# A change to a kernel

A Trainium2 kernel in raw Bass. Each change is traced through the code before it is run; then its result is given, and at the end why.

## The inputs

From the reference program:

~~~python
kernel_name = 'mk_decoder_preln_d2_seqx_r8_85d0f6'
~~~

The reference program's inputs, by name, type and shape:

~~~text
x: float32 [4, 256, 256]
ctx_512: float32 [4, 256, 64]
mask_SxS2_bk1: bool [256, 256]
mask_BxS2_bf0: bool [4, 256]
L0_attn_Wq: float32 [3, 256, 256]
L0_attn_Wk: float32 [3, 256, 256]
L0_attn_Wv: float32 [3, 256, 256]
L0_attn_fc_w: float32 [256, 256]
L0_attn_fc_b: float32 [256]
L0_xattn_W_k: float32 [64, 64]
L0_xattn_b_k: float32 [64]
L0_xattn_ln_gamma: float32 [256]
L0_xattn_ln_beta: float32 [256]
L0_ffn_W_up: float32 [16, 448, 256]
L0_ffn_W_gate: float32 [16, 448, 256]
L0_ffn_W_down: float32 [16, 256, 448]
L0_ffn_gate_inp: float32 [16, 256]
L1_attn_Wq: float32 [256, 256]
L1_attn_Wk: float32 [256, 256]
L1_attn_Wv: float32 [256, 256]
L1_attn_Wb: float32 [256, 16]
L1_attn_bb: float32 [16]
L1_attn_Wo: float32 [256, 256]
L1_xattn_Wq: float32 [64, 64]
L1_xattn_bq: float32 [64]
L1_xattn_Wk: float32 [64, 64]
L1_xattn_bk: float32 [64]
L1_ffn_gate_w: float32 [256, 64]
L1_ffn_gate_proj: float32 [64, 256, 96]
L1_ffn_up_proj: float32 [64, 256, 96]
L1_ffn_down_proj: float32 [64, 96, 256]
~~~

## The kernel

This version passes the check below. Parts that the changes do not touch are left out, as marked.

~~~python
from contextlib import ExitStack
import numpy as np
import concourse.bass as bass
from concourse import mybir
F32 = mybir.dt.float32
F32R = mybir.dt.float32r
BF16 = mybir.dt.bfloat16
F16 = mybir.dt.float16
I32 = mybir.dt.int32
U8 = mybir.dt.uint8
ALU = mybir.AluOpType
ACT = mybir.ActivationFunctionType
AX = mybir.AxisListType
P = 128
B, S, C = 4, 256, 256
TOKENS = B * S
TILES = TOKENS // P
TPB = S // P
KC = C // P
DC = 64
# ... lines 21 to 51 left out
def rsqrt(dve, link, out, v, t):
    link(dve.tensor_scalar(t.bitcast(I32), v.bitcast(I32), 1, None, ALU.logical_shift_right))
    link(dve.tensor_scalar(out.bitcast(I32), t.bitcast(I32), -1.0, float(0x5F3759DF), ALU.mult, ALU.add))
    for _ in range(3):
        link(dve.scalar_tensor_tensor(out=t, in0=out, scalar=-0.5, in1=out, op0=ALU.mult, op1=ALU.mult))
        link(dve.tensor_tensor(t, t, v, ALU.mult))
        link(dve.scalar_tensor_tensor(out=out, in0=t, scalar=1.5, in1=out, op0=ALU.add, op1=ALU.mult))
def split_matmul(pe, out, stationary, moving, start, stop):
    for n, (a, b) in enumerate(PASSES):
        last = pe.matmul(out, stationary[a], moving[b], start=start and n == 0, stop=stop and n == 2,
                         skip_group_check=True)
    return last
def prologue(nc, k, io, norm):
    sem = lambda name: stage_semaphore(nc, k, name)
    with ExitStack() as own:
        tmp = lambda name, shape, dt: own.enter_context(nc.sbuf_tensor(name, shape, dt))
        ctx_t = tmp("ctx_t", [DC + 1, TOKENS], F32)
        wkv = tmp("wkv", [DC + 1, DC], F32)
        wqx = tmp("wqx", [DC + 1, DC], F32)
        wkx = tmp("wkx", [DC + 1, DC], F32)
# ... lines 72 to 83 left out
        with nc.Block() as block:
            @block.sync
            def _(sp):
                sp.dma_start(ctx_t[0:DC, :], io["ctx_t"]).then_inc(loaded_ctx, 16)
                for tile, w, bias in ((wkv, io["x0_wt"], io["x0_b"]), (wqx, io["x1_wqt"], io["x1_bq"]),
                                      (wkx, io["x1_wkt"], io["x1_bk"])):
                    sp.dma_start(tile[0:DC, :], w).then_inc(loaded_ctx, 16)
                    sp.dma_start(tile[DC:DC + 1, :], bias.rearrange("(a n) -> a n", a=1)).then_inc(loaded_ctx, 16)
# ... lines 92 to 103 left out
            def _(pe):
                pe.wait_ge(loaded_ctx, 16 * 7)
                pe.wait_ge(ones_set, 1)
                for n, (kind, i) in enumerate(jobs):
# ... lines 108 to 116 left out
                    if kind in (KVT, QX, KX):
                        w = {KVT: wkv, QX: wqx, KX: wkx}[kind]
                        last = pe.matmul(bank[0:DC, :], w[:], ctx_t[:, i * 512:(i + 1) * 512], start=True, stop=True)
                    elif kind == KV:
                        for t in range(TILES):
                            last = pe.matmul(bank[:, t * DC:(t + 1) * DC], ctx_t[:, t * P:(t + 1) * P], wkv[:],
# ... lines 123 to 135 left out
            def _(act):
                for n, (kind, i) in enumerate(jobs):
                    bank = k.ps[:, n % 8, :]
                    act.wait_ge(product, n + 1)
                    if kind in (KVT, QX, KX):
                        out = {KVT: k.kv_t, QX: q_x, KX: k_x}[kind]
                        act.activation(out[:, i * 512:(i + 1) * 512], bank[0:DC, :], ACT.Copy).then_inc(high_out, 1)
                    elif kind == KV:
                        act.activation(k.kv[:].rearrange("p t d -> p (t d)"), bank, ACT.Copy).then_inc(high_out, 1)
# ... lines 145 to 152 left out
            def _(dve):
                dve.memset(k.one[:], 1.0)
                dve.memset(ctx_t[DC:DC + 1, :], 1.0).then_inc(ones_set, 1)
# ... lines 156 to 167 left out
def norm_tensors(nc, k, scope, whole=True):
    k.norms += 1
    k.xn = scope.enter_context(nc.sbuf_tensor(f"xn_{k.norms}", [P, TILES, C], F32))
    k.xt = [scope.enter_context(nc.sbuf_tensor(f"xt{s}_{k.norms}", [P, KC, TOKENS], F32R)) for s in range(2)]
    k.xt_whole = scope.enter_context(nc.sbuf_tensor(f"xt_whole_{k.norms}", [P, KC, TOKENS], F32)) if whole else None
class LayerNorm:
    def __init__(self, nc, k, name):
        sem = lambda what: stage_semaphore(nc, k, f"{name}_{what}")
        self.k = k
        self.stats, self.step, self.normed = sem("stats"), sem("step"), sem("normed")
        self.turned, self.high_out, self.low_out = sem("turned"), sem("high"), sem("low")
    def normalise(self, dve, arrivals=None):
# ... lines 180 to 182 left out
        for i in range(TILES):
            if arrivals is not None and i % TPB == 0:
                dve.wait_ge(arrivals[i // TPB], 16)
# ... lines 186 to 190 left out
        link(dve.tensor_scalar(k.ln_v[:], mv[:, :, 1], LN_EPS, None, ALU.add))
# ... lines 192 to 195 left out
    def split_low(self, dve):
        k, high_out, low_out = self.k, self.high_out, self.low_out
        for i in range(TILES):
            dve.wait_ge(high_out, i + 1)
            dve.tensor_tensor(k.xt[1][:, :, i * P:(i + 1) * P],
                              k.ps[:, i % 4, 0:KC * P].rearrange("p (a c) -> p a c", a=KC),
                              k.xt[0][:, :, i * P:(i + 1) * P].bitcast(F32), ALU.subtract).then_inc(low_out, 1)
    def turn(self, pe, split=True):
        k, normed, turned = self.k, self.normed, self.turned
        for i in range(TILES):
            pe.wait_ge(normed, i + 1)
            if i >= 4:
                pe.wait_ge(self.low_out if split else self.high_out, i - 3)
            for c in range(KC):
                last = pe.transpose(k.ps[:, i % 4, c * P:(c + 1) * P], k.xn[:, i, c * P:(c + 1) * P], k.ident[:])
            last.then_inc(turned, 1)
    def copy_out(self, act, split=True):
        k, turned, high_out = self.k, self.turned, self.high_out
        to = k.xt[0] if split else k.xt_whole
        for i in range(TILES):
            act.wait_ge(turned, i + 1)
            act.activation(to[:, :, i * P:(i + 1) * P],
                           k.ps[:, i % 4, 0:KC * P].rearrange("p (a c) -> p a c", a=KC), ACT.Copy)\
               .then_inc(high_out, 1)
class Router:
    def __init__(self, nc, k, name, weights, experts):
        self.k, self.weights, self.experts = k, weights, experts
    def multiply(self, pe, norm):
        k, gate_w = self.k, self.weights.gate_w
        pe.wait_ge(self.weights.gate_in, 16)
        for t in range(TILES):
            pe.wait_ge(norm.high_out, t + 1)
            for c in range(KC):
                last = pe.matmul(k.ps[:, 6, t * self.experts:(t + 1) * self.experts],
# ... lines 230 to 236 stand in the diff
    with nc.Block() as block:
        @block.sync
        def _(sp):
            if fetch is not None:
                fetch(sp, norm)
        @block.gpsimd
        def _(pool):
            if prepare is not None:
                prepare(pool, norm)
        @block.vector
        def _(dve):
# ... lines 248 to 254 stand in the diff
                if router is not None:
                    router.multiply(pe, norm)
        @block.scalar
# ... lines 258 to 264 stand in the diff
def attention0(nc, k, io):
    sem = lambda what: stage_semaphore(nc, k, f"a0_{what}")
    with ExitStack() as own:
        tmp = lambda name, shape, dt: own.enter_context(nc.sbuf_tensor(name, shape, dt))
        y = [[tmp(f"a0_y{h}{s}", [P, KC, TOKENS], F32R) for s in range(2)] for h in range(AH)]
        e32 = tmp("a0_e32", [P, 2, TPB, S], F32)
        e = [tmp(f"a0_e{s}", [P, 2, TPB, S], F32R) for s in range(2)]
        v32 = tmp("a0_v32", [P, 2, TPB, C], F32)
        v = [tmp(f"a0_v{s}", [P, 2, TPB, C], F32R) for s in range(2)]
        nmax = tmp("a0_nmax", [P, 2, TPB], F32)
        den = tmp("a0_den", [P, 2, TPB], F32)
        rden = tmp("a0_rden", [P, 2, TPB], F32)
        fcb = tmp("a0_fcb", [P, C], F32)
        y_product, y_high, y_low = sem("y_product"), sem("y_high"), sem("y_low")
        bias_in, biased = sem("bias_in"), sem("biased")
        scored, maxed, exped, e_high, e_low = sem("scored"), sem("maxed"), sem("exped"), sem("e_high"), sem("e_low")
        valued, v_done, summed, added, step = sem("valued"), sem("v_done"), sem("summed"), sem("added"), sem("step")
        y_jobs = [(h, m, half) for h in range(AH) for m in range(KC) for half in range(2)]
        its = [(b, h) for b in range(B) for h in range(AH)]
        with nc.Block() as block:
            @block.sync
            def _(sp):
                sp.dma_start(fcb[:], io["a0_fcb"].rearrange("(a n) -> a n", a=1).broadcast_to([P, C])).then_inc(bias_in, 16)
            @block.gpsimd
            def _(pool):
                pool.wait_ge(bias_in, 16)
                for t in range(TILES):
                    last = pool.tensor_tensor(k.x[:, t, :], k.x[:, t, :], fcb[:], ALU.add)
                last.then_inc(biased, 1)
            @block.tensor
            def _(pe):
                for n, (h, m, half) in enumerate(y_jobs):
                    if n >= 4:
                        pe.wait_ge(y_low, n - 3)
                    for c in range(KC):
                        last = split_matmul(pe, k.ps[:, n % 4, :],
                                            [t[:, h, c, m * P:(m + 1) * P] for t in k.m_],
                                            [t[:, c, half * 512:(half + 1) * 512] for t in k.xt],
# ... lines 303 to 319 left out
                for n, (b, h) in enumerate(its):
                    if n >= 2:
                        pe.wait_ge(exped, n - 1)
                    for m in range(TPB):
                        for c in range(KC):
                            tok = b * S + m * P
                            last = split_matmul(pe, k.ps[:, 4 + n % 2, m * S:(m + 1) * S],
                                                [t[:, c, tok:tok + P] for t in k.xt],
# ... lines 328 to 332 left out
                    for m in range(TPB):
                        for c in range(KC):
                            tok = b * S + m * P
                            last = split_matmul(pe, k.ps[:, 6 + n % 2, m * C:(m + 1) * C],
                                                [t[:, c, tok:tok + P] for t in k.xt],
# ... lines 338 to 364 left out
            def _(dve):
# ... lines 366 to 371 left out
                def add(b):
# ... lines 373 to 376 left out
                    dve.tensor_tensor(xb, k.ps[:, b % 2, :].rearrange("p (t c) -> p t c", t=TPB), xb, ALU.add)\
                       .then_inc(added, 1)
                def maxima(n):
                    dve.wait_ge(scored, n + 1)
                    if n >= 2:
                        dve.wait_ge(exped, n - 1)
                    dve.tensor_reduce(nmax[:, n % 2, :], k.ps[:, 4 + n % 2, :].rearrange("p (t c) -> p t c", t=TPB),
                                      AX.X, ALU.max, negate=True).then_inc(maxed, 1)
                maxima(0)
                for n, (b, h) in enumerate(its):
                    if n + 1 < len(its):
                        maxima(n + 1)
                    dve.wait_ge(exped, n + 1)
                    link(dve.reciprocal(rden[:, n % 2, :], den[:, n % 2, :]))
                    dve.wait_ge(valued, n + 1)
                    for m in range(TPB):
                        last = dve.tensor_scalar(v32[:, n % 2, m, :], k.ps[:, 6 + n % 2, m * C:(m + 1) * C],
                                                 rden[:, n % 2, m:m + 1], 1.0 / AH, ALU.mult, ALU.mult)
                    link(last)
                    if n >= 2:
                        dve.wait_ge(summed, n - 1)
                    link(dve.tensor_copy(v[0][:, n % 2, :, :], v32[:, n % 2, :, :]))
                    dve.tensor_tensor(v[1][:, n % 2, :, :], v32[:, n % 2, :, :], v[0][:, n % 2, :, :].bitcast(F32),
                                      ALU.subtract).then_inc(v_done, 1)
                    dve.wait_ge(e_high, n + 1)
                    dve.tensor_tensor(e[1][:, n % 2, :, :], e32[:, n % 2, :, :], e[0][:, n % 2, :, :].bitcast(F32),
                                      ALU.subtract).then_inc(e_low, 1)
                    if h == 1 and b >= 1:
                        add(b - 1)
                add(B - 1)
def cross0(nc, k, io, weights):
    sem = lambda what: stage_semaphore(nc, k, f"x0_{what}")
# ... lines 409 to 415 stand in the diff
        beta = tmp("x0_beta", [P, S], F32)
# ... lines 417 to 423 stand in the diff
        scale = float(C) ** -0.5
        with nc.Block() as block:
            @block.sync
            def _(sp):
                for tile, row in ((gamma, io["x0_gamma"]), (beta, io["x0_beta"])):
                    sp.dma_start(tile[:], row.rearrange("(a n) -> a n", a=1).broadcast_to([P, S])).then_inc(loaded, 16)
                weights.fetch_first(sp)
                sp.wait_ge(scores_out, B)
                sp.dma_start(k.scores_x, scores_x[:]).then_inc(k.scores_x_out, 16)
                sp.wait_ge(k.scores_x_out, 16)
            @block.gpsimd
            def _(pool):
                weights.prepare(pool)
# ... lines 437 to 445 stand in the diff
                    pe.wait_ge(mid_out, b + 1)
                    for t in range(TPB):
                        tok = b * S + t * P
                        last = pe.matmul(k.ps[:, 4 + b, t * S:(t + 1) * S], mid[:, tok:tok + P],
                                         k.kv_t[:, b * S:(b + 1) * S], start=True, stop=True)
                    last.then_inc(sim_product, 1)
                for b in range(B):
                    for t in range(TPB):
                        tok = b * S + t * P
                        last = pe.matmul(k.ps[:, b, t * S:(t + 1) * S], k.q_x[:, tok:tok + P],
                                         k.k_x[:, b * S:(b + 1) * S], start=True, stop=True)
                    last.then_inc(scores_product, 1)
            @block.scalar
            def _(act):
                for b in range(B):
                    act.wait_ge(mid_product, b + 1)
                    act.activation(mid[:, b * S:(b + 1) * S], k.ps[0:DC, b, 0:S], ACT.Copy, scale=scale)\
                       .then_inc(mid_out, 1)
                for b in range(B):
                    act.wait_ge(scores_product, b + 1)
                    act.activation(scores_x[:, b * TPB:(b + 1) * TPB, :].rearrange("p t s -> p (t s)"), k.ps[:, b, :],
                                   ACT.Copy, scale=float(DC) ** -0.5).then_inc(scores_out, 1)
                for t in range(TILES):
                    act.wait_ge(ready, t + 1)
                    act.activation(sim[:, t, :], sim[:, t, :], ACT.Exp, bias=nmax[:, t:t + 1],
                                   accum_out=den[:, t:t + 1]).then_inc(exped, 1)
# ... lines 472 to 481 stand in the diff
                    dve.bn_stats(k.ln_stats[:, t, :], k.ps[:, 4 + t // TPB, (t % TPB) * S:(t % TPB + 1) * S])\
                       .then_inc(stats, 1)
                for t in range(TILES):
                    dve.wait_ge(stats, t + 1)
                    last = dve.bn_aggr(k.ln_mv[:, t, :], k.ln_stats[:, t, :])
                link(last)
                link(dve.tensor_scalar(k.ln_v[:], k.ln_mv[:, :, 1], 1e-6, None, ALU.add))
                rsqrt(dve, link, k.ln_rstd[:], k.ln_v[:], k.ln_t[:])
                dve.wait_ge(loaded, 32)
                for t in range(TILES):
                    dve.scalar_tensor_tensor(out=sim[:, t, :], in0=k.ps[:, 4 + t // TPB, (t % TPB) * S:(t % TPB + 1) * S],
                                             scalar=k.ln_mv[:, t, 0:1], in1=gamma[:], op0=ALU.subtract, op1=ALU.mult)\
                        .then_inc(scaled, 1)
                for t in range(TILES):
                    dve.wait_ge(scaled, t + 1)
                    link(dve.scalar_tensor_tensor(out=sim[:, t, :], in0=sim[:, t, :], scalar=k.ln_rstd[:, t:t + 1],
                                                  in1=beta[:], op0=ALU.mult, op1=ALU.add))
                    dve.tensor_reduce(nmax[:, t:t + 1], sim[:, t, :], AX.X, ALU.max, negate=True).then_inc(ready, 1)
                for t in range(TILES):
                    dve.wait_ge(exped, t + 1)
                    link(dve.reciprocal(rden[:, t:t + 1], den[:, t:t + 1]))
                    dve.scalar_tensor_tensor(out=k.x[:, t, :], in0=sim[:, t, :], scalar=rden[:, t:t + 1],
                                             in1=k.x[:, t, :], op0=ALU.mult, op1=ALU.add).then_inc(added, 1)
                dve.wait_ge(added, TILES)
def top_weights(dve, link, k, logits, r, chosen, width, top, wait_exp, signal_exp):
    for t in range(TILES):
        last = dve.max(r.top8[:, t, :], logits[:, t, 0:width])
    link(last)
    link(dve.tensor_tensor(r.e[:], logits[:, :, 0:width],
                           r.top8[:, :, 0:1].broadcast_to([P, TILES, width]), ALU.subtract))
# ... lines 512 to 516 left out
        last = dve.match_replace(chosen[:, t, :], r.top8[:, t, :], logits[:, t, :], -r.least)
# ... lines 518 to 523 left out
    link(dve.tensor_reduce(r.sum[:], r.w[:], AX.X, ALU.add))
# ... lines 525 to 530 left out
HALF = TOKENS // 2
SLOTS = P
BLOCKS0 = (TOKENS * TOP0 - E0) // SLOTS + E0
# ... lines 534 to 542 left out
class Experts0Tables:
    def __init__(self, nc, k, io, own):
        sem = lambda what: stage_semaphore(nc, k, f"e0_{what}")
        tmp = lambda name, shape, dt: own.enter_context(nc.sbuf_tensor(f"e0_{name}", shape, dt))
        self.k, self.gate = k, io["e0_router"]
        self.gate_w = tmp("gate_w", [P, KC, E0], F32)
        self.before = tmp("before", [P, P], BF16)
# ... lines 550 to 562 left out
        self.rows = nc.dram_tensor("e0_rows", (TOKENS + SLOTS, ROW), F32, kind="Internal").ap()
        self.total = nc.dram_tensor("e0_total", (TOKENS + SLOTS, C), F32, kind="Internal").ap()
# ... lines 565 to 567 left out
    def fetch_first(self, sp):
        sp.dma_start(self.gate_w[:], self.gate.rearrange("(k p) e -> p k e", p=P)).then_inc(self.gate_in, 16)
        sp.wait_ge(self.tail_set, 1)
        for e in range(W0RING):
            self.fetch(sp, e)
    def fetch(self, sp, e):
        pair, j, ring = e // 2, e % 2, e % W0RING
        weights_in = self.weights_in[ring]
        for m in range(2):
            whole = self.sources[m][pair].rearrange("p (k n) -> p k n", k=KC)
            to = self.w[:, ring, m * KC * H0:(m + 1) * KC * H0].rearrange("p (k n) -> p k n", k=KC)
            full, rest = H0T * P * j, 2 * H0T * P + H0R * j
            sp.dma_start(to[:, :, 0:H0T * P], whole[:, :, full:full + H0T * P]).then_inc(weights_in, 16)
            sp.dma_start(to[:, :, H0T * P:H0], whole[:, :, rest:rest + H0R]).then_inc(weights_in, 16)
# ... lines 582 to 584 left out
    def prepare(self, pool):
# ... lines 586 to 601 left out
        pool.iota(self.lane_spare[:], [[0, 1]], base=TOKENS, channel_multiplier=1,
# ... lines 603 to 608 left out
        pool.iota(self.tokens[:, :, 0], [[P, TILES]], base=-TOKENS, channel_multiplier=1,
                  allow_small_or_imprecise_dtypes=True).then_inc(const_set, 1)
    def write_rows(self, sp, norm):
        k = self.k
        sp.wait_ge(self.const_set, 14)
        sp.dma_start(self.rows[TOKENS:TOKENS + SLOTS, :], self.zero[:]).then_inc(self.rows_out, 16)
        sp.dma_start(self.total[TOKENS:TOKENS + SLOTS, :], self.zero[:, 0:C]).then_inc(self.total_out, 16)
        sp.dma_start(self.total[0:TOKENS, :].rearrange("(t p) c -> p t c", p=P), k.x[:]).then_inc(self.total_out, 16)
        sp.wait_ge(norm.normed, TILES)
        sp.dma_start(self.rows[0:TOKENS, 0:C].rearrange("(t p) c -> p t c", p=P), k.xn[:]).then_inc(self.rows_out, 16)
        sp.wait_ge(self.rows_out, 16 * 2)
        sp.wait_ge(self.total_out, 16 * 2)
def experts0(nc, k, io, tables):
    sem = lambda what: stage_semaphore(nc, k, f"e0_{what}")
    with ExitStack() as own:
        tmp = lambda name, shape, dt: own.enter_context(nc.sbuf_tensor(f"e0_{name}", shape, dt))
# ... lines 625 to 661 left out
        turned, xt_out, up_product, silu_done, h_done = (sem("turned"), sem("xt_out"), sem("up_product"),
# ... lines 663 to 665 left out
        with nc.Block() as block:
            @block.sync
            def _(sp):
                sp.wait_ge(w_ready, 1)
                sp.dma_start(tables.rows[0:TOKENS, C:ROW].rearrange("(t p) c -> p t c", p=P), wt[:])\
# ... lines 671 to 676 left out
                for e in range(W0RING, E0):
                    freed = sp.value_load(last_block[0:1, e - W0RING:e - W0RING + 1], min_val=1, max_val=BLOCKS0)
                    sp.wait_ge(down_done, freed)
                    tables.fetch(sp, e)
# ... lines 681 to 685 left out
                for b in range(B):
# ... lines 687 to 689 left out
            def _(pool):
                def gather(b):
                    pool.wait_ge(id_set, b + 1)
                    if b >= XGRING:
                        pool.wait_ge(turned, b - XGRING + 1)
# ... lines 695 to 698 left out
                def scatter(b):
# ... lines 700 to 702 left out
                    pool.indirect_dma_start(out=tables.total[:, :],
                                            out_offset=bass.IndirectOffsetOnAxis(ap=ids[:, b:b + 1], axis=0),
                                            in_=y[:, b % 2, :], in_offset=None, compute_op=ALU.add)\
# ... lines 706 to 713 left out
            def _(pe):
# ... lines 715 to 732 left out
                def turn(b):
# ... lines 734 to 739 left out
                    last.then_inc(turned, 1)
# ... lines 741 to 789 left out
            def _(act):
                act.wait_ge(shifted, 1)
                act.activation(ex[:], ex[:], ACT.Exp).then_inc(exped, 1)
                def out_xt(b):
                    act.wait_ge(turned, b + 1)
# ... lines 795 to 820 left out
            def _(dve):
# ... lines 822 to 840 left out
                link(dve.tensor_reduce(wsum[:], wt[:], AX.X, ALU.add))
# ... lines 842 to 850 left out
                link(dve.tensor_reduce(needed[:], over[:], AX.X, ALU.add))
                link(dve.tensor_tensor(summand[:], needed[:].rearrange("p (o e) -> p o e", o=1).broadcast_to([P, E0, E0]),
                                       tables.upto[:], ALU.mult))
                link(dve.tensor_reduce(ends[:], summand[:], AX.X, ALU.add))
# ... lines 855 to 858 left out
                link(dve.tensor_reduce(expert_f[:], tables.past[:, :, 1:E0 + 1], AX.X, ALU.add))
# ... lines 860 to 863 left out
                link(dve.scalar_tensor_tensor(
                    out=slot[:], in0=starts[:].rearrange("p (o e) -> p o e", o=1).broadcast_to([P, TILES, E0]),
                    scalar=float(SLOTS), in1=k.ps[:, 7, 0:TILES * E0].rearrange("p (t e) -> p t e", t=TILES),
                    op0=ALU.mult, op1=ALU.add))
                link(dve.scalar_tensor_tensor(out=slot[:], in0=slot[:], scalar=SHIFT, in1=chosen[:],
                                              op0=ALU.add, op1=ALU.mult))
                def places(b):
                    some = slice(b, b + CHUNK0)
# ... lines 872 to 875 left out
                    link(dve.tensor_reduce(place[:, some, :], masked[:], AX.X, ALU.add))
                def match(b):
# ... lines 878 to 881 left out
                    dve.scalar_tensor_tensor(
# ... lines 883 to 885 left out
                        op0=ALU.add, op1=ALU.is_equal).then_inc(hit, 1)
                def name(b):
                    dve.wait_ge(listed, b + 1)
                    link(dve.tensor_copy(id_back[:], k.ps[:, 7, 0:2]))
                    link(dve.scalar_tensor_tensor(out=id_back[:, 0:1], in0=id_back[:, 1:2], scalar=tables.lane_back[:, 0:1],
                                                  in1=id_back[:, 0:1], op0=ALU.mult, op1=ALU.add))
                    dve.tensor_tensor(ids[:, b:b + 1], id_back[:, 0:1], tables.lane_spare[:], ALU.add).then_inc(id_set, 1)
# ... lines 893 to 914 left out
HN, HD = 16, 16
BLOCK = 32
# ... lines 917 to 924 left out
def attention1(nc, k, io):
    sem = lambda what: stage_semaphore(nc, k, f"a1_{what}")
    with ExitStack() as own:
        tmp = lambda name, shape, dt: own.enter_context(nc.sbuf_tensor(f"a1_{name}", shape, dt))
# ... lines 929 to 935 left out
        turned = [[half.rearrange("p (x i s) -> p x i s", x=2, i=2) for half in (region[:, 0:2 * 2 * S], region[:, 2 * 2 * S:])]
# ... lines 937 to 939 left out
        de = nc.dram_tensor("a1_de", (B, P // BLOCK, 4, HN // 4, TPB, BLOCK, BLOCK), F32, kind="Internal").ap()
        dqk = nc.dram_tensor("a1_dqk", (2, HD, HN // 2, 2, 2, S), F32, kind="Internal").ap()
        def spread_slots(sp, b):
            for m in range(3):
                for a, part in enumerate((0, 1, 0) if m == RK else (0, 0, 1)):
                    for i in range(2):
                        first = SLOT * i + HD * a
                        rows = turned[b][part][:, min(m, 1), i, :] if b < B - 1 else dqk[part, :, :, min(m, 1), i, :]
                        sp.dma_start(lt[b % 2][first:first + HD, m, :, :].bitcast(F32), rows).then_inc(slots_in[b % 2], 16)
        dy = nc.dram_tensor("a1_dy", (B, 4, HN // 4, TPB, P // BLOCK, BLOCK, BLOCK), F32, kind="Internal").ap()
# ... lines 950 to 972 left out
        with ExitStack() as first:
            norm_tensors(nc, k, first, whole=False)
# ... lines 975 to 982 left out
            def fetch(sp, norm):
# ... lines 984 to 991 left out
            def convert(act):
                act.wait_ge(w_in, 16 * 7)
                act.activation(w[0][:], w32[:], ACT.Copy).then_inc(w_split, 1)
            def prepare(pool, norm):
# ... lines 996 to 1017 left out
            layernorm(nc, k, "ln3", fetch, prepare, convert, arrivals=k.x_back)
            with nc.Block() as block:
# ... lines 1020 to 1024 left out
                def _(pool):
                    for t in range(TILES):
# ... lines 1027 to 1030 left out
                        pool.tensor_tensor(qk[:, t % 2, :, :, :, :].rearrange("p x i d g -> p x g i d"), by_pair(ra), by_pair(rb),
                                           ALU.add).then_inc(rotated, 1)
                @block.tensor
                def _(pe):
                    def project_tile(t):
# ... lines 1036 to 1038 left out
                        for at, n, bank in ((0, NW, 0), (NW, VB, 1)):
                            for c in range(KC):
                                last = split_matmul(pe, k.ps[:, 2 * (t % 3) + bank, 0:n],
                                                    [x[:, c, t * P:(t + 1) * P] for x in k.xt],
# ... lines 1043 to 1060 left out
                def _(act):
                    def high(t):
                        act.wait_ge(qk_turned, t + 1)
                        act.activation(turned[t // TPB][0][:, :, :, t % TPB * P:(t % TPB + 1) * P].rearrange("p x i s -> p (x i) s").bitcast(F32R),
# ... lines 1065 to 1074 left out
                def _(dve):
                    def low(t):
                        part = lambda n: turned[t // TPB][n][:, :, :, t % TPB * P:(t % TPB + 1) * P].rearrange("p x i s -> p (x i) s")
# ... lines 1078 to 1094 left out
                    dve.tensor_tensor(beta[:], beta[:], bb[:].rearrange("p (a h) -> p a h", a=1).broadcast_to([P, TILES, HN]),
                                      ALU.add)
# ... lines 1097 to 1099 left out
        srow = tmp("srow", [P, B, HN, TPB], F32)
# ... lines 1101 to 1116 left out
        xt = [tmp(f"xtri{j}", [P, HN // 4, BLOCKS1, BLOCK], F32) for j in range(2)]
        PAIRS1 = HN
        parts = lambda b: range(2) if b == B - 1 else range(1)
# ... lines 1120 to 1124 left out
        quarter = lambda h: slice(BLOCK * (h % 4), BLOCK * (h % 4 + 1))
# ... lines 1126 to 1137 left out
        PAIRS = PAIRS1 * B
        LAST = PAIRS1 * (B - 1) + ADD + 1
        def due(step, at):
            b, rest = divmod(step - at, PAIRS1)
            return b if rest == 0 and 0 <= b < B else -1
# ... lines 1143 to 1157 left out
        with nc.Block() as block:
            @block.gpsimd
            def _(pool):
                pool.memset(u[:], 0.0).then_inc(u_zeroed, 1)
                link = make_link(pool, d_step)
                def diagonal(b, n):
# ... lines 1164 to 1167 left out
                    for q in range(P // BLOCK):
                        for t in range(TPB):
                            col = (2 * P if t else 0) + BLOCK * q
                            rows = slice(BLOCK * q, BLOCK * (q + 1))
                            pool.tensor_copy(dg[rows, head % 4:head % 4 + 2, head // 4, t, :], e[rows, at % 2, :, col:col + BLOCK])\
                                .then_inc(diag_out, 1)
                for b in range(B):
# ... lines 1175 to 1180 left out
                    if b == B - 1:
# ... lines 1182 to 1193 left out
            def _(sp):
# ... lines 1195 to 1205 left out
                for part in range(2):
                    sp.dma_start(dqk[part].rearrange("d g x i s -> (d g) (x i s)"),
                                 turned[B - 1][part].rearrange("p x i s -> p (x i s)")).then_inc(qk_out, 16)
# ... lines 1209 to 1214 left out
                for b in range(B):
                    if b + 2 < B:
# ... lines 1217 to 1221 left out
                    if b + 1 < B:
# ... lines 1223 to 1226 left out
                    for g in range(4):
                        sp.dma_start(xt[b % 2][BLOCK * g:BLOCK * (g + 1), :, :, :].rearrange("c i s r -> c (i s) r"),
                                     dy[b, g].rearrange("i t q c r -> c (i t q) r")).then_inc(xt_in[b % 2], 16)
                    if b + 1 < B:
                        blocks_in(b + 1)
            @block.tensor
            def _(pe):
                def scores(b, n):
# ... lines 1235 to 1240 left out
                    for i in range(2):
                        g, rows = (head + i) // 2, slice(SLOT * i, SLOT * i + 3 * HD)
# ... lines 1243 to 1266 left out
                def turn_s(b):
# ... lines 1268 to 1273 left out
                    for q in range(P // BLOCK):
                        rows = slice(BLOCK * q, BLOCK * (q + 1))
# ... lines 1276 to 1301 left out
                def solve_block(b, s, part):
                    q = s % 4
                    rows = slice(BLOCK * q, BLOCK * (q + 1))
                    if s == 0 and part == 0:
# ... lines 1306 to 1308 left out
                        pe.wait_ge(et_out, 2 * PAIRS1 * b + (HN if b < B - 1 else 2 * HN))
# ... lines 1310 to 1315 left out
                    for h in heads_of(b, part):
                        right = rhs[quarter(h), h // 4, :] if s else vq[quarter(h), 0, TPB * b, h // 4, :]
                        last = pe.matmul(k.ps[quarter(h), bank_of(part), 256 + h // 4 * HD:256 + (h // 4 + 1) * HD],
                                         xt[b % 2][quarter(h), h // 4, s, :], right, start=True, stop=True,
                                         skip_group_check=True)
                    last.then_inc(u_product, done_by(b))
                def attend(b, heads):
                    if heads[0] == 0:
                        pe.wait_ge(u_out, 16 * (b + 1))
                        pe.wait_ge(et_out, 2 * PAIRS1 * (b + 1))
                        if b + 1 < B:
                            pe.wait_ge(s_in, b + 2)
                    a = et[QK][b % 2]
                    for h in heads:
                        rows = slice(2 * HD * (h % 8 // 2), 2 * HD * (h % 8 // 2 + 1))
# ... lines 1331 to 1373 left out
            def _(act):
                def exps(b, n):
# ... lines 1376 to 1382 left out
                    for i in range(2):
                        bank = k.ps[:, 2 * (at % 2) + i, :]
                        for t, cols in ((0, slice(0, P)), (1, slice(P, E1COLS))):
# ... lines 1386 to 1415 left out
            def _(dve):
                link = make_link(dve, done_step)
                dve.wait_ge(u_zeroed, 1)
                def maxima(b, n):
# ... lines 1420 to 1422 left out
                    for t, cols in ((0, slice(0, P)), (1, slice(P, E1COLS))):
# ... lines 1424 to 1444 left out
                def invert(b, steps):
                    for kind, a, z in steps:
                        n = z - a
                        if (kind, a) == ("W", 0) and b < B - 1:
# ... lines 1449 to 1462 left out
                        last = dve.tensor_reduce(to, terms, AX.X, ALU.add, negate=negate)
# ... lines 1464 to 1473 left out
                def right_side(b, s, part):
# ... lines 1475 to 1481 left out
                    some = slice(heads_of(b, part)[0] // 4, (heads_of(b, part)[-1] + 1) // 4)
# ... lines 1483 to 1488 left out
                def out_u(b, s, part):
                    t, q = s // 4, s % 4
                    rows = slice(BLOCK * q, BLOCK * (q + 1))
# ... lines 1492 to 1514 left out
                def add(b):
                    dve.wait_ge(wo_product, b + 1)
                    xb = k.x[:, TPB * b:TPB * (b + 1), :]
                    dve.tensor_tensor(xb, k.ps[:, 7, :].rearrange("p (t c) -> p t c", t=TPB), xb, ALU.add).then_inc(added, 1)
                for step in range(LAST):
# ... lines 1520 to 1527 left out
                    for b, columns in events(step, HALVES):
                        if b == B - 1:
# ... lines 1530 to 1534 left out
                    if due(step, WEIGH_O) >= 0:
                        weigh_o(due(step, WEIGH_O))
                    if due(step, ADD) >= 0:
                        add(due(step, ADD))
                    if due(step, FACTORS) >= 0:
                        factors(due(step, FACTORS))
                    if due(step, S_IN) >= 0:
                        bring_s(due(step, S_IN))
def cross1(nc, k, io, weights):
    sem = lambda what: stage_semaphore(nc, k, f"x1_{what}")
    with ExitStack() as own:
        tmp = lambda name, shape, dt: own.enter_context(nc.sbuf_tensor(f"x1_{name}", shape, dt))
        scores = tmp("scores", [P, TILES, S], F32)
        query_mask = tmp("query_mask", [P, TPB, S], U8)
        key_mask = tmp("key_mask", [P, B, S], U8)
        query_far = tmp("query_far", [P, TPB, S], BF16)
        key_far = tmp("key_far", [P, B, S], BF16)
        identb = tmp("identb", [P, P], BF16)
        nmax = tmp("nmax", [P, TILES], F32)
        den = tmp("den", [P, TILES], F32)
        loaded, step, ready, exped, mask_set = sem("loaded"), sem("step"), sem("ready"), sem("exped"), sem("mask_set")
        mask_in, mask_cast = sem("mask_in"), sem("mask_cast")
        far = lambda t: k.ps[:, t // TPB, (t % TPB) * S:(t % TPB + 1) * S]
        def fetch(sp, norm):
            sp.dma_start(query_mask[:], io["x1_mask"].rearrange("(t p) s -> p t s", p=P)).then_inc(mask_in, 16)
            sp.dma_start(key_mask[:], io["x1_pad"].rearrange("(a b) s -> a b s", a=1).broadcast_to([P, B, S]))\
              .then_inc(mask_in, 16)
            sp.dma_start(scores[:], k.scores_x).then_inc(loaded, 16)
            weights.fetch_first(sp)
        def convert(act):
            act.activation(identb[:], k.ident[:], ACT.Copy).then_inc(mask_cast, 1)
# ... lines 1566 to 1572 stand in the diff
                pe.wait_ge(mask_cast, 3)
                for b in range(B):
                    for t in range(TPB * b, TPB * (b + 1)):
                        pe.matmul(far(t), identb[:], query_far[:, t % TPB, :], start=True, stop=False, skip_group_check=True)
                        last = pe.matmul(far(t), identb[:], key_far[:, b, :], start=False, stop=True, skip_group_check=True)
                    last.then_inc(mask_set, 1)
            @block.scalar
            def _(act):
                for t in range(TILES):
                    act.wait_ge(ready, t // TPB + 1)
                    act.activation(scores[:, t, :], scores[:, t, :], ACT.Exp, bias=nmax[:, t:t + 1]).then_inc(exped, 1)
                weights.spread_out(act)
            @block.vector
            def _(dve):
                link = make_link(dve, step)
                dve.wait_ge(loaded, 16)
                for b in range(B):
                    tiles = slice(TPB * b, TPB * (b + 1))
                    link(dve.tensor_tensor(scores[:, tiles, :], scores[:, tiles, :], k.xn[:, tiles, :], ALU.mult))
                    dve.wait_ge(mask_set, b + 1)
                    link(dve.tensor_tensor(scores[:, tiles, :], scores[:, tiles, :],
                                           k.ps[:, b, :].rearrange("p (t s) -> p t s", t=TPB), ALU.add))
                    dve.tensor_reduce(nmax[:, tiles], scores[:, tiles, :], AX.X, ALU.max, negate=True).then_inc(ready, 1)
                for t in range(TILES):
                    dve.wait_ge(exped, t + 1)
                    link(dve.scalar_tensor_tensor(out=scores[:, t, :], in0=far(t), scalar=-0.5, in1=scores[:, t, :],
                                                  op0=ALU.is_gt, op1=ALU.mult, accum_out=den[:, t:t + 1]))
                    link(dve.reciprocal(den[:, t:t + 1], den[:, t:t + 1]))
                    last = dve.scalar_tensor_tensor(out=k.x[:, t, :], in0=scores[:, t, :], scalar=den[:, t:t + 1],
                                                    in1=k.x[:, t, :], op0=ALU.mult, op1=ALU.add)
                link(last)
# ... lines 1604 to 1607 left out
class Experts1Weights:
    def __init__(self, nc, k, io, own):
        sem = lambda what: stage_semaphore(nc, k, f"e1_{what}")
        tmp = lambda name, shape, dt: own.enter_context(nc.sbuf_tensor(f"e1_{name}", shape, dt))
# ... lines 1612 to 1618 left out
        self.x_whole = k.xt_whole
        self.xb = tmp("xb", [P, KC, TOKENS], BF16)
        self.h = [tmp(f"h{j}", [P, TOKENS], BF16) for j in range(2)]
# ... lines 1622 to 1625 left out
    def fetch(self, sp, i, j):
# ... lines 1627 to 1630 left out
    def fetch_first(self, sp):
        sp.dma_start(self.gate_w[:], self.gate.rearrange("(k p) e -> p k e", p=P)).then_inc(self.gate_in, 16)
        for j in range(RING):
            self.fetch(sp, 0, j)
    def prepare(self, pool, norm):
        pool.tensor_tensor(self.pattern[:], self.k.ident[:, 0:E1], self.k.ident[:, E1:P], ALU.add).then_inc(self.pattern_set, 1)
# ... lines 1637 to 1642 left out
    def convert(self, act):
# ... lines 1644 to 1647 left out
    def finish(self, act, norm):
        act.wait_ge(norm.high_out, TILES)
        act.activation(self.xb[:], self.x_whole[:], ACT.Copy).then_inc(self.x_cast, 1)
def experts1(nc, k, io, out, weights):
    sem = lambda what: stage_semaphore(nc, k, f"e1_{what}")
    with ExitStack() as own:
        tmp = lambda name, shape, dt: own.enter_context(nc.sbuf_tensor(f"e1_{name}", shape, dt))
        w, spread, cast_done, weights_in, routed = (weights.w, weights.spread, weights.cast_done, weights.weights_in,
                                                    weights.routed)
# ... lines 1657 to 1662 left out
        w_turned = tmp("w_turned", [P, TOKENS], F16)
        xb, h, zeroed, x_cast = weights.xb, weights.h, weights.zeroed, weights.x_cast
# ... lines 1665 to 1674 left out
        with nc.Block() as block:
            @block.sync
            def _(sp):
                with sp.Fori(1, CHUNKS // RING) as i:
                    for j in range(RING):
                        sp.wait_ge(cast_done, RING * i + j + 1)
                        weights.fetch(sp, i, j)
# ... lines 1682 to 1686 left out
            def _(pool):
                with pool.Fori(1, CHUNKS // RING) as i:
                    for j in range(RING):
                        pool.wait_ge(weights_in[j], 16 * i + 16)
                        pool.wait_ge(down_done, RING * i + j + 2)
                        weights.cast(pool, j)
            @block.tensor
            def _(pe):
# ... lines 1695 to 1710 left out
                pe.wait_ge(weights.spread_set, 1)
                with pe.Fori(0, CHUNKS // RING) as i:
                    for j in range(RING):
                        n = RING * i + j
                        pe.wait_ge(cast_done, n + RING + 1)
                        for half in range(2):
                            tok = slice(half * HALF, (half + 1) * HALF)
                            ring = lambda kind: k.ps[:, (3 * (2 * j + half) + kind) % 4, :]
                            pe.wait_ge(h_done, 2 * n + half + 1)
                            for c in range(KC):
                                last = pe.matmul(ring(0), w[:, j, c * P:(c + 1) * P], xb[:, c, tok],
# ... lines 1722 to 1724 left out
                            pe.matmul(ring(1), spread[:, bass.ds(n * P, P)], w_turned[:, tok], start=True, stop=True)\
                              .then_inc(w_product, 1)
                            pe.wait_ge(sw_done, 2 * n + half + 1)
                            for c in range(KC):
                                last = pe.matmul(ring(2), w[:, j, C + c * P:C + (c + 1) * P], xb[:, c, tok],
# ... lines 1730 to 1754 left out
            def _(dve):
# ... lines 1756 to 1766 left out
                with dve.Fori(0, CHUNKS // RING) as i:
                    for j in range(RING):
                        for half in range(2):
                            n = 2 * j + half
                            tok = slice(half * HALF, (half + 1) * HALF)
# ... lines 1772 to 1779 left out
                            dve.tensor_tensor(h[j % 2][:, tok], k.ps[:, (3 * n + 2) % 4, :], sw[:, half, :], ALU.mult)\
                               .then_inc(h_done, 1)
                for t in range(TILES):
                    dve.wait_ge(ob_out, t + 1)
                    dve.tensor_tensor(k.x[:, t, :], k.x[:, t, :], ob[:, t, :], ALU.add).then_inc(rounded, 1)
def build_program(nc, io, out):
    with ExitStack() as ctx:
        k = State(ctx)
        sb = lambda name, shape, dt: ctx.enter_context(nc.sbuf_tensor(name, shape, dt))
        k.ps = ctx.enter_context(nc.psum_tensor("ps", [P, 8, 512], F32))
        k.x = sb("x", [P, TILES, C], F32)
        k.ident = sb("ident", [P, P], F32)
        k.one = sb("one", [P, 1], F32)
        k.ln_stats = sb("ln_stats", [P, TILES, 6], F32)
        k.ln_mv = sb("ln_mv", [P, TILES, 2], F32)
        k.ln_rstd = sb("ln_rstd", [P, TILES], F32)
        k.ln_t = sb("ln_t", [P, TILES], F32)
        k.ln_v = sb("ln_v", [P, TILES], F32)
        k.scores_x = nc.dram_tensor("scores_x", (P, TILES, S), F32, kind="Internal").ap()
        k.scores_x_out = ctx.enter_context(nc.semaphore("scores_x_out"))
        k.x_back = [ctx.enter_context(nc.semaphore(f"x_back{b}")) for b in range(B)]
        with ExitStack() as early:
            norm_tensors(nc, k, early)
            sbe = lambda name, shape, dt: early.enter_context(nc.sbuf_tensor(name, shape, dt))
            k.kv_t = sbe("kv_t", [DC, TOKENS], F32)
            k.kv = sbe("kv", [P, TILES, DC], F32)
            k.q_x = sbe("q_x", [DC, TOKENS], F32)
            k.k_x = sbe("k_x", [DC, TOKENS], F32)
            with ExitStack() as first:
                sbf = lambda name, shape, dt: first.enter_context(nc.sbuf_tensor(name, shape, dt))
                k.m_ = [sbf(f"m_{s}", [P, AH, KC, C], F32R) for s in range(2)]
                k.g_ = [sbf(f"g_{s}", [P, AH, KC, C], F32R) for s in range(2)]
# ... lines 1812 to 1818 stand in the diff
            experts0(nc, k, io, tables0)
        release_semaphores(nc, k)
        attention1(nc, k, io)
        with ExitStack() as late:
            norm_tensors(nc, k, late)
            release_semaphores(nc, k)
            weights1 = Experts1Weights(nc, k, io, late)
            cross1(nc, k, io, weights1)
            layernorm(nc, k, "ln5", convert=weights1.convert, router=(weights1, E1), split=False, finish=weights1.finish)
            experts1(nc, k, io, out, weights1)
def expert_pairs(w, down=False):
    pairs = w.reshape(PAIRS, 2, H0, C)
    rows = np.concatenate([pairs[:, 0, 0:384], pairs[:, 1, 0:384], pairs[:, 0, 384:], pairs[:, 1, 384:]], axis=1)
    if down:
        return np.ascontiguousarray(rows.reshape(PAIRS, HP, P, C).transpose(0, 2, 1, 3)).reshape(PAIRS, P, HP * C)
    return np.ascontiguousarray(rows.reshape(PAIRS, HP * P, KC, P).transpose(0, 3, 2, 1)).reshape(PAIRS, P, HP * C)
def expert_chunks(gate, up, down):
    inward = lambda w: w.transpose(1, 0, 2).reshape(KC, P, CHUNKS, P).transpose(2, 1, 0, 3).reshape(CHUNKS, P, C)
    return np.ascontiguousarray(np.concatenate([inward(gate), inward(up), down.reshape(CHUNKS, P, C)], axis=2))
def rope_tables():
    half = HD // 2
    freq = (np.float32(1.0) / np.float32(10000.0) ** (np.arange(half, dtype=np.float32) / np.float32(half)))
    angle = np.arange(S, dtype=np.float32)[:, None] * freq.astype(np.float32)[None, :]
    cos, sin = np.cos(angle).astype(np.float32), np.sin(angle).astype(np.float32)
    tables = np.stack([np.concatenate([cos, cos], 1), np.concatenate([-sin, sin], 1)], axis=1)
    return np.ascontiguousarray(tables * np.float32(0.5))
def laid_out(a):
    t = lambda name, *axes: np.ascontiguousarray(np.transpose(np.asarray(a[name]), axes))
    whole = lambda name: np.ascontiguousarray(np.asarray(a[name]))
    return {
        "x": whole("x"),
        "ctx_t": t("ctx_512", 2, 0, 1).reshape(DC, TOKENS),
        "a0_wq": whole("L0_attn_Wq"), "a0_wk": whole("L0_attn_Wk"), "a0_wv": whole("L0_attn_Wv"),
        "a0_fct": t("L0_attn_fc_w", 1, 0), "a0_fcb": whole("L0_attn_fc_b"),
        "x0_wt": t("L0_xattn_W_k", 1, 0), "x0_b": whole("L0_xattn_b_k"),
        "x0_gamma": whole("L0_xattn_ln_gamma"), "x0_beta": whole("L0_xattn_ln_beta"),
        "x1_wqt": t("L1_xattn_Wq", 1, 0), "x1_bq": whole("L1_xattn_bq"),
        "x1_wkt": t("L1_xattn_Wk", 1, 0), "x1_bk": whole("L1_xattn_bk"),
        "a1_wq": whole("L1_attn_Wq"), "a1_wk": whole("L1_attn_Wk"), "a1_wv": whole("L1_attn_Wv"),
        "a1_wb": whole("L1_attn_Wb"), "a1_bb": whole("L1_attn_bb"), "a1_wo": whole("L1_attn_Wo"),
        "rope": rope_tables(),
        "x1_mask": whole("mask_SxS2_bk1"), "x1_pad": whole("mask_BxS2_bf0"),
        "e1_router": whole("L1_ffn_gate_w"),
        "e1_w": expert_chunks(whole("L1_ffn_gate_proj"), whole("L1_ffn_up_proj"), whole("L1_ffn_down_proj")),
# ... lines 1863 to 1867 left out
def kernel(**inputs):
# ... lines 1869 to 1875 left out
    out = nc.dram_tensor("out", (B, S, C), F32, kind="ExternalOutput").ap()
# ... lines 1877 to 1879 left out
~~~

## The check

Each version is built for the chip and then run in the instruction-level simulator with its race detector on. The run must end, and the outputs must be finite and agree with the reference within bounds. A version can fail by a data race, a semaphore race, a deadlock, NaN or inf, wrong values, a read of memory that it has not written, or a refusal by the build. The simulator fills memory that was never written with NaN and refuses most reads of bytes that still belong to an earlier tile.

## Change 1, to the kernel above

~~~diff
--- before.py
+++ after.py
@@ -230,7 +230,7 @@
                                  k.xt_whole[:, c, t * P:(t + 1) * P], gate_w[:, c, :], start=c == 0, stop=c == KC - 1,
                                  skip_group_check=True)
         last.then_inc(self.weights.routed, 1)
-def layernorm(nc, k, name, fetch=None, prepare=None, convert=None, router=None, arrivals=None, split=True, finish=None):
+def layernorm(nc, k, name, fetch=None, prepare=None, convert=None, router=None, arrivals=None, split=True, turned=True, finish=None):
     norm = LayerNorm(nc, k, name)
     if router is not None:
         router = Router(nc, k, name, *router)
@@ -248,7 +248,7 @@
             norm.normalise(dve, arrivals)
             if split:
                 norm.split_low(dve)
-        if split or router is not None:
+        if turned:
             @block.tensor
             def _(pe):
                 norm.turn(pe, split)
@@ -258,7 +258,7 @@
         def _(act):
             if convert is not None:
                 convert(act)
-            if split or router is not None:
+            if turned:
                 norm.copy_out(act, split)
             if finish is not None:
                 finish(act, norm)
@@ -409,7 +409,6 @@
     with ExitStack() as own:
         tmp = lambda name, shape, dt: own.enter_context(nc.sbuf_tensor(name, shape, dt))
         mid = tmp("x0_mid", [DC, TOKENS], F32)
-        p32 = tmp("x0_p32", [P, KC, TOKENS], F32)
         sim = tmp("x0_sim", [P, TILES, S], F32)
         scores_x = tmp("scores_x_sb", [P, TILES, S], F32)
         gamma = tmp("x0_gamma", [P, S], F32)
@@ -417,7 +416,7 @@
         nmax = tmp("x0_nmax", [P, TILES], F32)
         den = tmp("x0_den", [P, TILES], F32)
         rden = tmp("x0_rden", [P, TILES], F32)
-        loaded, whole, mid_product, mid_out = sem("loaded"), sem("whole"), sem("mid_product"), sem("mid_out")
+        loaded, mid_product, mid_out = sem("loaded"), sem("mid_product"), sem("mid_out")
         sim_product, stats, step, ready, exped, added = (sem("sim_product"), sem("stats"), sem("step"), sem("ready"),
                                                          sem("exped"), sem("added"))
         scaled, scores_product, scores_out = sem("scaled"), sem("scores_product"), sem("scores_out")
@@ -437,9 +436,8 @@
             @block.tensor
             def _(pe):
                 for b in range(B):
-                    pe.wait_ge(whole, b + 1)
                     for c in range(KC):
-                        last = pe.matmul(k.ps[0:DC, b, 0:S], k.kv[:, b * TPB + c, :], p32[:, c, b * S:(b + 1) * S],
+                        last = pe.matmul(k.ps[0:DC, b, 0:S], k.kv[:, b * TPB + c, :], k.xt_whole[:, c, b * S:(b + 1) * S],
                                          start=c == 0, stop=c == KC - 1)
                     last.then_inc(mid_product, 1)
                 for b in range(B):
@@ -472,10 +470,6 @@
             @block.vector
             def _(dve):
                 link = make_link(dve, step)
-                for b in range(B):
-                    tok = slice(b * S, (b + 1) * S)
-                    dve.tensor_tensor(p32[:, :, tok], k.xt[0][:, :, tok].bitcast(F32), k.xt[1][:, :, tok].bitcast(F32),
-                                      ALU.add).then_inc(whole, 1)
                 for t in range(TILES):
                     if t % TPB == 0:
                         dve.wait_ge(sim_product, t // TPB + 1)
@@ -1566,7 +1560,7 @@
             act.wait_ge(mask_in, 32)
             act.activation(query_far[:], query_mask[:], ACT.Copy, scale=MASKED).then_inc(mask_cast, 1)
             act.activation(key_far[:], key_mask[:], ACT.Copy, scale=MASKED).then_inc(mask_cast, 1)
-        layernorm(nc, k, "ln4", fetch, weights.prepare, convert, split=False)
+        layernorm(nc, k, "ln4", fetch, weights.prepare, convert, split=False, turned=False)
         with nc.Block() as block:
             @block.tensor
             def _(pe):
@@ -1812,7 +1806,7 @@
                 prologue(nc, k, io, LayerNorm(nc, k, "ln0"))
                 attention0(nc, k, io)
             release_semaphores(nc, k)
-            layernorm(nc, k, "ln1")
+            layernorm(nc, k, "ln1", split=False)
             tables0 = Experts0Tables(nc, k, io, early)
             cross0(nc, k, io, tables0)
             layernorm(nc, k, "ln2", tables0.write_rows, router=(tables0, E0), split=False)
~~~

### Trace

1. Hunks in order.
- `layernorm` gains the keyword `turned=True`, placed before `finish`.
- The tensor block's condition becomes `if turned:`.
- The `copy_out` condition becomes `if turned:`.
- `cross0` drops the SBUF tensor `p32` ([P, KC, TOKENS] F32, 2*1024*4 = 8192 bytes per partition).
- `cross0` drops the semaphore `whole`.
- The PE loop drops `pe.wait_ge(whole, b + 1)` and its moving operand becomes `k.xt_whole[:, c, b * S:(b + 1) * S]`; the output stays in banks 0 to 3, partitions 0 to 63.
- DVE drops the four `p32` additions and their `whole` increments.
- ln4 gets `turned=False`.
- ln1 gets `split=False`, so `turned` stays True.

2. The condition, call by call.
- ln1: split False, turned True, router None. PE turns and ACT copies. Under the old condition this combination would have skipped both.
- ln2 and ln5: split False with a router, turned True. Both blocks run as before.
- ln3: positional `fetch, prepare, convert`, then `arrivals=`; split True, turned True. As before.
- ln4: split False, no router, turned False. Neither runs, as before; `convert` still runs.
- `finish` is passed by keyword at ln5, so its shifted position does not matter. ln0 is built as a `LayerNorm` directly and does not go through this function.

3. Who writes `k.xt_whole` under that name before `cross0`? ln1's `copy_out(act, False)` picks `to = k.xt[0] if split else k.xt_whole`. `norm_tensors(nc, k, early)` uses `whole=True`, so it is a [P, KC, TOKENS] F32 tensor that lives across ln1 and cross0. For i = 0 it writes columns 0:128 of both c; for i = 3, 384:512; for i = 7, 896:1024. All 1024 columns of both chunks are covered. PE reads 0:256 for b = 0 up to 768:1024 for b = 3, so no byte read is unwritten.

4. ln1's ring by hand, with split False. PE tile 0 waits `normed >= 1`, transposes into bank 0 columns 0:128 and 128:256, and increments `turned` to 1. ACT waits for 1, reads bank 0 columns 0:256, and `high_out` becomes 1. Tile 4 reuses bank 0 and waits `high_out >= 1`, which is the read of tile 0. Tile 7 reuses bank 3 and waits `high_out >= 4`, which is the read of tile 3. DVE no longer reads these banks, since `split_low` is skipped, so `high_out` is the only release needed. `low_out` is neither incremented nor awaited. Nothing hangs here, and no bank is touched by two engines at once.

5. After ln1, does anything order ACT's last writes before PE's first read? No printed wait names `high_out` 5 to 8 in this configuration, and cross0's PE now begins straight with the matmul. The order has to come from the end of `nc.Block()`. The Trainium skill does not say what that end does, so the passing code's dependencies are the evidence to test. In attention0, PE job n = 0 has no wait (`if n >= 4`) and reads `k.xt`, which the preceding prologue's engines filled. In old cross0, DVE read `k.xt[1]`, the output of its own last `split_low` instruction, with no wait. The page "VectorE: DVE Perf Modes" says that the DRAIN after each op does not make a same-engine read-after-write safe, so the Block end likely supplies completion there. Likewise ln4 leaves `k.xn` written by DVE, and cross1 first reads it after waiting only on `loaded`.

6. Do those cases cover ACT as writer and PE as reader? The first includes another engine's writes reaching PE, since `k.xt` is never written by PE. Which of its writes an omitted prologue wait covers cannot be seen. A Block end that completes DVE's work before other engines continue would have to treat ACT alike for the new read of tiles 4 to 7 to be safe too. The old cross0 also let PE read `k.q_x` and `k.k_x`, written by ACT in the prologue, with no local wait naming them. The new read of tiles 4 to 7 rests on the join of step 5.

7. Could cross0's first PE writes to banks 0 to 3 collide with ln1's last ACT reads of those banks? ACT's tile 7 reads bank 3, and PE's b = 3 writes bank 3. The Block join of step 5 separates them. The old `whole` wait came after DVE's additions, not after anything in PSUM within cross0.

8. The rest of cross0, with the wait gone. b = 0: two matmuls into bank 0 columns 0:256 with start at c = 0; `mid_product` is 1. ACT copies out to `mid[:, 0:256]`; `mid_out` is 1. The sim loop waits `mid_out >= b + 1` and writes bank 4 + b. By its last trip `mid_out` is 4, so all ACT reads of banks 0 to 3 are complete before the scores loop overwrites them. ACT reading bank 0 while PE writes bank 1 involves different banks. DVE reads bank 4 only after `sim_product >= 1`, when PE may be in bank 5. At b = 3, bank 7 is written and `sim_product` reaches 4, which matches DVE's last wait, t = 6.

9. Names left dangling? `p32` and `whole` appeared in the allocation, the matmul, the wait and the additions; all are removed, and the printed cross0 body uses neither. The semaphore tuple has three names and three `sem` calls. DVE's `link` chain never counted `whole`, and its first instruction is now the `sim_product` wait followed by `bn_stats`. `k.ln_stats` was last read in ln1 by DVE, on the far side of the join.

10. Is the operand legal? The stationary operand `k.kv[:, b * TPB + c, :]` is F32 [128, 64], and the moving operand is F32 [128, 256] from SBUF partition 0. The dtype and shape are those of `p32`. The output is 256 fp32 columns, half a bank. Space shrinks by 8192 bytes per partition in cross0.

11. Are the values the same? `p32` was high + low of the normalised transpose; `xt_whole` is the ACT Copy of the same transpose in F32, so it is equal or slightly closer. Column order is token order in both.

12. Does the next writer of `xt_whole` overrun the reader? ln2's `copy_out` writes it one Block later, and ACT has already waited on `mid_product` 4 in cross0, so PE's reads are finished. Do later stages need `k.xt` from ln1? ln3 and attention1 allocate their own through `norm_tensors`; the omitted lines of experts0 cannot be checked, though its visible operands come from `rows` and `total`.

13. Weighing. Buffers, counts, banks, dtype and values all close. The riskiest new access is PE's read of `k.xt_whole` in cross0 against ACT's final `copy_out` of ln1. It is closed by the end of ln1's `with nc.Block() as block:`, a join that attention0's unguarded first `split_matmul` and old cross0's unguarded `k.xt[1]` read already depend on. The forecast is a pass, with a small residual chance of a race at that boundary.

Verdict before the run: it passes the check (chance of passing: 94 in 100).

### Result

The version passed the check. It also gave the right result on a Trainium2 chip.

## Why change 1 passed

A near version read memory that it had not written, or went out of bounds:

~~~text
RuntimeError: Attempt to read data for sbuf tensor xt_whole_1 (id: 17) accessed memory that's uninitialized
~~~

From that version to this one:

~~~diff
--- before.py
+++ after.py
@@ -231,5 +231,5 @@
                                  skip_group_check=True)
         last.then_inc(self.weights.routed, 1)
-def layernorm(nc, k, name, fetch=None, prepare=None, convert=None, router=None, arrivals=None, split=True, finish=None):
+def layernorm(nc, k, name, fetch=None, prepare=None, convert=None, router=None, arrivals=None, split=True, turned=True, finish=None):
     norm = LayerNorm(nc, k, name)
     if router is not None:
@@ -249,5 +249,5 @@
             if split:
                 norm.split_low(dve)
-        if split or router is not None:
+        if turned:
             @block.tensor
             def _(pe):
@@ -259,5 +259,5 @@
             if convert is not None:
                 convert(act)
-            if split or router is not None:
+            if turned:
                 norm.copy_out(act, split)
             if finish is not None:
@@ -1561,5 +1561,5 @@
             act.activation(query_far[:], query_mask[:], ACT.Copy, scale=MASKED).then_inc(mask_cast, 1)
             act.activation(key_far[:], key_mask[:], ACT.Copy, scale=MASKED).then_inc(mask_cast, 1)
-        layernorm(nc, k, "ln4", fetch, weights.prepare, convert, split=False)
+        layernorm(nc, k, "ln4", fetch, weights.prepare, convert, split=False, turned=False)
         with nc.Block() as block:
             @block.tensor
~~~

The rule comes from the code and the message: bytes must be written before they are read. `cross0` now reads `k.xt_whole[:, c, b * S:(b + 1) * S]` on PE, and only `copy_out` with `split` false fills it, through `to = k.xt[0] if split else k.xt_whole`. That makes the ln1 call with `split=False` the sole writer before `cross0`.

In the near version the tensor block and the `norm.copy_out` call stood under `if split or router is not None:`. The ln1 call has `split=False` and no router, so both `norm.turn` and `norm.copy_out` vanished. The message names `xt_whole_1`, the tensor of the first `norm_tensors` call; the reader is likely the first matmul of `cross0`. With `if turned:` and the default `turned=True`, eight copies cover columns 0 to 1023 of both chunks.

Without `split_low`, the PSUM ring is held by `pe.wait_ge(self.low_out if split else self.high_out, i - 3)`: tile 4 waits for the read of tile 0, tile 7 for that of tile 3. No local wait orders the copies of tiles 4 to 7 before PE's reads in the next block. Likely the end of `nc.Block()` orders them. The race detector reported nothing there, and the separate chip run gave the right result.

The trace in hindsight. The forecast was right. Steps 2 and 3 decided it: step 2 observed that under the old condition ln1 "would have skipped both", which is exactly the near version's fault, and step 3 followed the writer into `k.xt_whole` over all 1024 columns. Steps 5 and 6 rested partly on prologue lines left out and inferred the join at the end of a Block from other unguarded reads; the pass agrees with that inference for the simulator. Step 9's last reader of `k.ln_stats` in ln1 and step 12's remark on `experts0` also rested on left-out lines.

To carry over. When a reader is moved to a buffer filled by a helper that builds its blocks conditionally, evaluate that condition for the exact call before the read, and confirm both that the writer is built and which buffer its flags select.
